# A change to a kernel

A Trainium2 kernel in raw Bass. Each change is traced through the code before it is run; then its result is given, and at the end why.

## The inputs

The reference program's inputs, by name, type and shape:

~~~text
x: float32 [625, 1024]
src: int32 [20000]
dst: int32 [20000]
edge_type_2: int32 [20000]
L0_gnn_ln_weight: float32 [1024]
L0_gnn_W_rel: float32 [2, 1024, 286]
L0_gnn_W_root: float32 [1024, 286]
L0_gnn_conv_bias: float32 [286]
L0_gnn_wo_weight: float32 [286, 1024]
L0_ffn_rW: float32 [1024, 8]
L0_ffn_rb: float32 [8]
L0_ffn_W1: float32 [8, 1024, 256]
L0_ffn_b1: float32 [8, 256]
L0_ffn_W2: float32 [8, 256, 1024]
L0_ffn_b2: float32 [8, 1024]
L0_ffn_sW1: float32 [2, 1024, 256]
L0_ffn_sb1: float32 [2, 256]
L0_ffn_sW2: float32 [2, 256, 1024]
L0_ffn_sb2: float32 [2, 1024]
~~~

## The kernel

This version passes the check below. Parts that the changes do not touch are left out, as marked.

~~~python
import concourse.bass as bass
from concourse import mybir
from contextlib import ExitStack
F32 = mybir.dt.float32
F32R = mybir.dt.float32r
F16 = mybir.dt.float16
I32 = mybir.dt.int32
U32 = mybir.dt.uint32
ALU = mybir.AluOpType
ACT = mybir.ActivationFunctionType
AX = mybir.AxisListType
class Tally:
# ... lines 13 to 20 left out
def program(nc, x, src, dst, rel, ln_w, w_rel, w_root, conv_b, wo, rw, rb, w1, b1, w2, b2, sw1, sb1, sw2, sb2, out):
    N, D = x.shape
    E = src.shape[0]
    R, _, F = w_rel.shape
    NE, _, HID = w1.shape
    NS = sw1.shape[0]
    NX = NE + NS
    P = 128
    T = -(-N // P)
    rows = [min(P, N - t * P) for t in range(T)]
    KD = D // P
    KH = HID // P
    NP = 628
    NL = NP // 2
    CE = 125
    CG = 4
    EG = CG * CE
    G = E // EG
# ... lines 39 to 43 left out
    NM = T * R * WD
# ... lines 45 to 50 left out
    DH = D // 2
    TOPK = 2
    NT = (TOPK * N + NE * (P - 1)) // P
    def row_parts(n):
        whole = n // 16 * 16
        return [(0, whole)] + ([(whole, n - whole)] if n > whole else [])
    ctx = ExitStack()
    with ctx:
        def sb(name, shape, dt=F32):
# ... lines 60 to 63 left out
        y_acc = sb("y_acc", [P, T, D])
        ident = sb("ident", [P, P])
        W_REL, W_ROOT, W_O = R * KD * F, KD * F, (2 * KF + 1) * D
        UNIT = KD * HID
# ... lines 68 to 85 left out
        sw2_hl = [[xt_flat[:, (2 * e + i) * UNIT:(2 * e + i + 1) * UNIT]
                   .rearrange("p (k n) -> p k n", k=KH) for i in range(2)] for e in range(NS)]
        B_GAP = 32
        KB = 2 * B_GAP + NX
        b2_hl = xt_flat[0:KB, 2 * NS * UNIT:2 * NS * UNIT + D]
        w_t = xt_flat[0:KB, 2 * NS * UNIT + D:2 * NS * UNIT + D + NP]
        ht_hl = [cut(ht_at + i * 2 * KH * NP, 2 * KH * NP).rearrange("p (q n) -> p q n", q=2 * KH) for i in range(2)]
# ... lines 93 to 98 left out
        big = sb("big", [P, max(T * R * ND, 6 * D)])
        a_t = big[:, 0:T * R * ND].rearrange("p (s r d) -> p s r d", s=T, r=R)
        xg = [big[:, 2 * UNIT + i * D:2 * UNIT + (i + 1) * D] for i in range(2)]
        NCG = 6
        cg = [big[:, i * D:(i + 1) * D] for i in range(NCG)]
        assert 2 * UNIT == 4 * D
# ... lines 105 to 107 left out
        tile = sb("tile", [P, (KF + 1) * D])
        wo_raw = tile[:, 0:KF * D].rearrange("p (k n) -> p k n", k=KF)
        tail_raw = tile[0:TAIL, KF * D:(KF + 1) * D]
        NXN = 3
        xn = [tile[:, i * D:(i + 1) * D] for i in range(NXN)]
        xg_t = tile[:, 0:D]
        h_act = [tile[:, D + i * HID:D + (i + 1) * HID].rearrange("p (m n) -> p m n", m=KH) for i in range(2)]
        sw2_raw = sb("sw2_raw", [P, UNIT])[:, :]
        h_in_at = D + 2 * HID + T * (P + NT)
        h_in = [tile[:, h_in_at + i * HID:h_in_at + (i + 1) * HID] for i in range(2)]
        assert h_in_at + 2 * HID <= (KF + 1) * D
        xrow = nc.dram_tensor("xrow", [N, D], F32).ap()
        yrow = nc.dram_tensor("yrow", [NT * P, D], F32).ap()
# ... lines 121 to 124 left out
        work = sb("work", [P, 2 * D])
        dst_f, src_f, rel_f = (work[0:G, i * EG:(i + 1) * EG] for i in range(3))
        dst_i, rel_i, src_i = (sw2_raw[0:G, i * EG:(i + 1) * EG].bitcast(I32) for i in range(3))
        assert 3 * EG <= UNIT
        N_SH, N_MH = 8, 5
        src_hot = [sw2_raw[0:CE, i * P * CG // 2:(i + 1) * P * CG // 2].bitcast(F16)
                   .rearrange("p (q k c) -> p q k c", q=CG // 2, c=2) for i in range(N_SH)]
        key_hot = [work[0:CE, i * NM * CG // 2:(i + 1) * NM * CG // 2].bitcast(F16)
                   .rearrange("p (q k c) -> p q k c", q=CG // 2, c=2) for i in range(N_MH)]
        assert N_SH * P * CG // 2 <= UNIT and N_MH * NM * CG // 2 <= 2 * D
        x3 = [work[:, i * D:(i + 1) * D] for i in range(2)]
        y_out = [work[:, i * D:(i + 1) * D] for i in range(2)]
        g_sb = [work[:, i * NP:(i + 1) * NP] for i in range(2)]
        late = sb("late", [P, D])
        iota_s = late[:, 0:P].bitcast(F16).rearrange("p (k c) -> p k c", c=2)
        iota_m = late[:, P:P + NM].bitcast(F16).rearrange("p (k c) -> p k c", c=2)
        idle = late[:, P + NM:P + NM + 256].bitcast(F16)
        assert P + NM + 256 <= D
# ... lines 143 to 149 left out
        EC = CG * G
        lo_t = mid[0:CE, 0:EC // 2].bitcast(F16).rearrange("p (g c) -> p g c", c=CG)
        v_t = mid[0:CE, EC // 2:EC].bitcast(F16).rearrange("p (g c) -> p g c", c=CG)
        hr_t, far_t, off_t, in_t = (mid[0:CE, (1 + i) * EC:(2 + i) * EC].rearrange("p (g c) -> p g c", c=CG)
                                    for i in range(4))
        hi_t = mid[0:CE, 4 * EC:5 * EC].bitcast(I32).rearrange("p (g c) -> p g c", c=CG)
# ... lines 156 to 160 left out
        NCOL = KD + NS * KH
# ... lines 162 to 164 left out
        b1_tile = sb("b1_tile", [P, KH, NT])
# ... lines 166 to 174 left out
        ends = sb("ends", [G, 2])
        d0_rows = sb("d0_rows", [G, P])
        over = sb("over", [G, 1])
        d0_b = sb("d0_b", [CE, G])
        d0_i = sb("d0_i", [1, G], I32)
        far_n = sb("far_n", [1, 2], I32)
        far_f = sb("far_f", [1, 2])
        w_base = sb("w_base", [CE, 1])
        far_d, far_m, far_u = (sb(f"far_{n}", [CE, CG]) for n in "dmu")
        far_v = sb("far_v", [CE, CG], F16)
# ... lines 185 to 194 left out
        hot = sb("hot", [P, 2, T, NE])
# ... lines 196 to 201 left out
        before = sb("before", [P, P], F16)
# ... lines 203 to 216 left out
        hot_lo = tile[:, D + 2 * HID:D + 2 * HID + T * P].bitcast(F16).rearrange("p (c n) -> p c n", c=2 * T)
        hot_hi = tile[:, D + 2 * HID + T * P:D + 2 * HID + T * (P + NT)].bitcast(F16).rearrange("p (c n) -> p c n", c=2 * T)
# ... lines 219 to 227 left out
        ps = [ctx.enter_context(nc.psum_tensor(f"ps{i}", [P, 2, 512], F32)) for i in range(4)]
# ... lines 229 to 243 left out
        s_b2lo = sem("s_btwolo")
# ... lines 245 to 276 left out
        s_fh = sem("s_farhot")
        s_fc = sem("s_farcount")
        s_fw = sem("s_farwindow")
        s_far = sem("s_far")
# ... lines 281 to 315 left out
        s_wts = sem("s_wts")
# ... lines 317 to 328 left out
        r_x = sem("r_x")
        r_u = sem("r_u")
        r_c = sem("r_c")
        r_h = sem("r_h")
        r_g = sem("r_g")
        r_hi = sem("r_hi")
        r_lo = sem("r_lo")
        r_w2hi = sem("r_wtwohi")
        r_w2lo = sem("r_wtwolo")
        r_d = sem("r_d")
        r_y = sem("r_y")
        f_y = sem("f_y")
        f_acc = sem("f_acc")
# ... lines 342 to 347 stand in the diff
        @block.sync
        def _(sp):
            def load_x(t):
                for at, n in row_parts(rows[t]):
                    sp.dma_start(y_acc[at:at + n, t, :], x[t * P + at:t * P + at + n, :]).then_inc(s_x[t], 16)
            def raw_free(n):
                sp.wait_ge(s_wlo[n - 2], KD)
            def load_rel(n):
                sp.dma_start(slot[n].rearrange("p (k f) -> p k f", k=KD),
                             w_rel[n].rearrange("(k p) f -> p k f", p=P)).then_inc(s_raw[n], 16)
            load_x(0)
            load_x(1)
            load_rel(0)
# ... lines 361 to 363 left out
            sp.dma_start(bias_row[:, :], conv_b.rearrange("(a n) -> a n", a=1).to_broadcast([P, F])).then_inc(s_convb, 16)
            raw_free(2)
            sp.dma_start(slot[0].rearrange("p (k f) -> p k f", k=KD),
                         w_root.rearrange("(k p) f -> p k f", p=P)).then_inc(s_raw[0], 16)
            sp.dma_start(rw_sb[:, :, :], rw.rearrange("(k p) e -> p k e", p=P)).then_inc(s_small, 16)
            sp.dma_start(rb_row[:, :], rb.rearrange("(a n) -> a n", a=1).to_broadcast([P, NE])).then_inc(s_small, 16)
            sp.wait_ge(s_xr, T)
            sp.dma_start(wo_raw, wo[0:KF * P, :].rearrange("(k p) n -> p k n", p=P)).then_inc(s_wo[0], 16)
            sp.wait_ge(s_tz, 1)
            for part in range(3):
                for at, n in row_parts(FT):
                    sp.dma_start(tail_raw[part * T_GAP + at:part * T_GAP + at + n],
                                 wo[KF * P + at:KF * P + at + n, :]).then_inc(s_wo[1], 16)
            sp.wait_ge(s_z, 1)
            for part in range(3):
                sp.dma_start(b2_raw[part * B_GAP:part * B_GAP + NE, :], b2).then_inc(s_b2, 16)
                sp.dma_start(b2_raw[part * B_GAP + NE:part * B_GAP + NX, :], sb2).then_inc(s_b2, 16)
            def keep_x3(t):
                sp.wait_ge(s_x3, t + 1)
                for at, n in row_parts(rows[t]):
                    sp.dma_start(xrow[t * P + at:t * P + at + n, :], x3[t % 2][at:at + n, :]).then_inc(s_x3d[t % 2], 16)
            def load_sw1(e):
                sp.dma_start(slot[1 - e][:, 0:UNIT].rearrange("p (k n) -> p k n", k=KD),
                             sw1[e].rearrange("(k p) n -> p k n", p=P)).then_inc(s_raw[1 - e], 16)
            def load_sw2(e):
                if e >= 1:
                    sp.wait_ge(s_lo, U_SW2 + e)
                sp.dma_start(sw2_raw.rearrange("p (k n) -> p k n", k=KH),
# ... lines 392 to 394 left out
            sp.wait_ge(s_slot1, 1)
            load_sw1(0)
            keep_x3(2)
            sp.wait_ge(s_agg, T)
# ... lines 399 to 401 left out
            def load_first_w1(e):
                sp.dma_start(big[:, e * UNIT:(e + 1) * UNIT].rearrange("p (k n) -> p k n", k=KD), w1v[e]) \
                    .then_inc(s_sp[e], 16)
            def load_first_w2(e):
                sp.wait_ge(s_lo, U_SW1 + NS - e)
                sp.dma_start(slot[e][:, 0:UNIT].rearrange("p (k n) -> p k n", k=KH), w2v[e]).then_inc(s_sp[e], 16)
# ... lines 408 to 414 left out
            for e in range(2):
                sp.wait_ge(s_sp[e], 32)
            sp.wait_ge(s_tab, 1)
            for i in range(NT):
                e = sp.value_load(tab[0:1, 0, i:i + 1], min_val=0, max_val=NE - 1)
                new = sp.value_load(tab[0:1, 1, i:i + 1], min_val=0, max_val=1)
                ring = sp.value_load(tab[0:1, 2, i:i + 1], min_val=0, max_val=1)
                if i >= 2:
                    sp.wait_ge(r_u, i - 1)
                sp.dma_start(big[:, bass.ds(ring * UNIT, UNIT)].rearrange("p (k n) -> p k n", k=KD),
                             w1v[bass.ds(e, 1)].rearrange("e p k n -> (e p) k n"), cond=new).then_inc(s_w1[i % 2], 16)
                if i >= 2:
                    sp.wait_ge(r_w2lo, i - 1)
                sp.dma_start(raw[:, bass.ds(ring * SLOT, UNIT)].rearrange("p (k n) -> p k n", k=KH),
# ... lines 429 to 439 stand in the diff
        gnn_units = [(kf2(slot[0], KD), rel_hl[0][:, 0], rel_hl[1][:, 0]),
                     (kf2(slot[1], KD), rel_hl[0][:, 1], rel_hl[1][:, 1]),
                     (kf2(slot[0], KD), root_hl[0], root_hl[1]),
                     (wo_raw, wo_hl[0], wo_hl[1]),
                     (tail_raw[2 * T_GAP:TAIL], wo_tail[2 * T_GAP:TAIL], wo_tail[2 * T_GAP:TAIL])]
        def unit_lo(eng, n):
            raw_v, hi_v, lo_v = gnn_units[n]
            eng.wait_ge(s_hi, n + 1 - NLN)
            eng.tensor_tensor(lo_v, raw_v, hi_v.bitcast(F32), ALU.subtract).then_inc(s_lo, 1)
        def weights_lo(eng, n):
            raw_v, hi_v, lo_v = gnn_units[n]
            for k in range(KD):
                eng.wait_ge(s_whi, n * KD + k + 1)
                ins = eng.scalar_tensor_tensor(lo_v[:, k], raw_v[:, k], col_t[:, k:k + 1], hi_v[:, k].bitcast(F32),
                                               ALU.mult, ALU.subtract)
# ... lines 455 to 458 left out
        def far_loops(eng):
            return (eng.value_load(far_n[0:1, 0:1], min_val=1, max_val=NW),
                    eng.value_load(far_n[0:1, 1:2], min_val=1, max_val=G))
        @block.gpsimd
        def _(pool):
# ... lines 464 to 471 left out
            k.mark(pool.iota(iota_s, [[1, P], [0, 2]], base=0, channel_multiplier=0,
                             allow_small_or_imprecise_dtypes=True))
            k.mark(pool.iota(iota_m, [[1, NM], [0, 2]], base=1, channel_multiplier=0,
# ... lines 475 to 479 left out
            k.mark(pool.memset(w_base[:, :], -float(WD)))
# ... lines 481 to 499 left out
            k.mark(pool.affine_select(out=before[:, :], in_=before[:, :], compare_op=ALU.is_ge, fill=0.0,
                                      base=-1, pattern=[[1, P]], channel_multiplier=-1))
            assert k.n == N_CONST
            cols = big.shape[1] // NZ
            assert NZ * cols == big.shape[1]
            def zero(first, last):
                for i in range(first, last):
                    pool.memset(big[:, i * cols:(i + 1) * cols], 0.0).then_inc(s_az, 1)
# ... lines 508 to 512 left out
            halves = minus_half[:, :].to_broadcast([P, T])
            def row_scales(tiles):
                n = tiles.stop - tiles.start
                pool.wait_ge(s_mv, tiles.stop)
                own.mark(pool.tensor_scalar(scale[:, tiles], variances[:, tiles], 1.0 + 1e-6, 1e-11, ALU.mult, ALU.add))
# ... lines 518 to 521 left out
            row_scales(slice(0, 3))
            zero(NZ // 2, NZ)
            row_scales(slice(3, T))
            own.mark(pool.tensor_scalar(rstd[:, :], variances, 1.0, 1e-5, ALU.mult, ALU.add))
# ... lines 526 to 528 left out
            own.mark(pool.tensor_scalar(rstd_1[:, :], rstd[:, :], 1.0, 1.0, ALU.mult, ALU.add))
# ... lines 530 to 532 left out
            def row_scale(t, n):
                r = rows[t]
                pool.wait_ge(s_mv, n + 1)
                own.mark(pool.tensor_scalar(rstd[0:r, t:t + 1], mv[0:r, t, 1:2], 1.0, 1e-5, ALU.mult, ALU.add))
# ... lines 537 to 550 left out
            pool.wait_ge(s_x3d[0], 16 * sum(len(row_parts(rows[t])) for t in range(0, T, 2)))
            pool.wait_ge(s_x3d[1], 16 * sum(len(row_parts(rows[t])) for t in range(1, T, 2)))
            pool.wait_ge(s_idx, 1)
            pool.wait_ge(s_agg, T)
            for i in range(NT):
                if i >= 2:
                    pool.wait_ge(r_t, i - 1)
                pool.indirect_dma_start(xg[i % 2], None, xrow, bass.IndirectOffsetOnAxis(tok_i[:, i:i + 1], 0)) \
# ... lines 559 to 562 left out
            for k in range(2 * T):
                t, j = k // 2, k % 2
                if k >= NCG:
                    pool.wait_ge(f_acc, 2 * (k - NCG) + 1)
                pool.indirect_dma_start(cg[k % NCG], None, yrow, bass.IndirectOffsetOnAxis(at_i[:, j, t:t + 1], 0)) \
                    .then_inc(s_cg[k % NCG], 16)
        def unit_views(e, second):
            return (kf2(sw2_raw, KH), *sw2_hl[e]) if second else (kf2(slot[1 - e][:, 0:UNIT], KD), *sw1_hl[e])
# ... lines 571 to 576 left out
        assert G + sum(LO_AT.values()) >= len(h_steps)
        def steps_of(g):
            def upto(g):
                return g + sum(n for at, n in LO_AT.items() if at <= g + 1)
            return h_steps[upto(g):upto(g + 1)]
        ACT_HOT = tuple(range(11, G, 2))
        def act_hots_upto(g):
            return sum(1 for a in ACT_HOT if a <= g)
        def count_bank(n):
            return ps[0][:, n % 2, 0:NM]
        def agg_views(t):
            bank = ps[2 + t % 2][0:rows[t]]
            half = (F + 1) // 2
            return bank[:, 0, 0:F], [[(0, bank[:, 1, 0:F + 1])],
                                     [(0, bank[:, 1, F + 1:F + 1 + half]), (half, bank[:, 0, F:2 * F + 1 - half])]]
# ... lines 592 to 600 left out
        def _(act):
            for to, frm, done in ((dst_i, dst, s_dst), (src_i, src, s_edge), (rel_i, rel, s_edge)):
                act.dma_start(to, frm.rearrange("(p e) -> p e", e=EG)).then_inc(done, 16)
# ... lines 604 to 610 left out
            def unit_hi(n):
                raw_v, hi_v, _ = gnn_units[n]
# ... lines 613 to 615 left out
                else:
                    raw_v, hi_v = tail_raw, wo_tail[0:TAIL]
                    act.wait_ge(s_wo[1], 16 * 3 * len(row_parts(FT)))
                act.activation(hi_v, raw_v, ACT.Copy).then_inc(s_hi, 1)
            def weights_hi(n, first=0, last=KD):
                raw_v, hi_v, _ = gnn_units[n]
# ... lines 622 to 624 left out
            def centre(t):
# ... lines 626 to 628 left out
                act.activation(xn[t % NXN][0:rows[t], :], y_acc[0:rows[t], t, :], ACT.Identity,
                               bias=mv[0:rows[t], t, 0:1], scale=-1.0).then_inc(s_n, 1)
            def stats_centre(t):
                r, row = rows[t], y_acc[0:rows[t], t, :]
                junk = xn[(t + 1) % NXN][0:r, :]
                act.wait_ge(s_x[t], 16 * len(row_parts(r)))
# ... lines 635 to 637 left out
                act.activation(mv[0:r, t, 0:1], sums[0:r, 0, t:t + 1], ACT.Copy, scale=1.0 / D).then_inc(s_sum, 1)
# ... lines 639 to 644 left out
                act.activation(mv[0:r, t, 1:2], sums[0:r, 1, t:t + 1], ACT.Copy, scale=1.0 / D).then_inc(s_mv, 1)
# ... lines 646 to 656 left out
            def add_normed(t):
                act.activation(y_acc[0:rows[t], t, :], y_acc[0:rows[t], t, :], ACT.Identity,
# ... lines 659 to 672 left out
            def src_distance(i):
                g = ACT_HOT[i]
                if g >= N_SH:
                    act.wait_ge(s_cnt, g - N_SH + 1)
                for c in range(CG):
                    ins = act.activation(src_hot[g % N_SH][:, c // 2, :, c % 2], iota_s[0:CE, :, 0], ACT.Abs,
                                         bias=neg_lo[:, g, c:c + 1])
                ins.then_inc(s_dist, 1)
            def src_hots(i):
                act.wait_ge(s_dist, i + 1)
                hot = src_hot[ACT_HOT[i] % N_SH]
                act.activation(hot, hot, ACT.Relu, bias=1.0, scale=-1.0).then_inc(s_shot, 1)
# ... lines 685 to 695 left out
            act.activation(neg_lo, lo_t, ACT.Copy, scale=-1.0).then_inc(s_neg, 1)
# ... lines 697 to 715 left out
            def split_hi(e, second):
                raw_v, hi_v, _ = unit_views(e, second)
# ... lines 718 to 722 left out
            def rows_out(t):
# ... lines 724 to 728 left out
                act.activation(x3[t % 2][0:r, :], y_acc[0:r, t, :], ACT.Identity,
# ... lines 730 to 759 left out
            def hidden(q):
                act.wait_ge(f_h, q + 1)
                if q < 2:
                    act.wait_ge(s_x3d[q], 16 * sum(len(row_parts(rows[t])) for t in range(q, T, 2)))
# ... lines 764 to 768 left out
            def hidden_hi(q):
                act.wait_ge(f_m, q + 1)
                act.activation(ht_hl[0][:, q, :], g_sb[q % 2], ACT.Copy).then_inc(f_hi, 1)
# ... lines 772 to 777 left out
            def tile_gelu(i):
# ... lines 779 to 783 left out
                for m in range(KH):
# ... lines 785 to 793 left out
            def w2_hi(i, ring):
# ... lines 795 to 797 left out
                act.activation(w2_hl[i % 2][0], raw[:, bass.ds(ring * SLOT, UNIT)].rearrange("p (k n) -> p k n", k=KH),
# ... lines 799 to 815 left out
            for i in range(NT):
# ... lines 817 to 824 left out
                if i in SW2_AT:
                    split_hi(SW2_AT.index(i), True)
                if i == 5:
                    act.wait_ge(s_b2, 96)
                    act.activation(b2_hl, b2_raw, ACT.Copy).then_inc(s_b2hi, 1)
        @block.vector
        def _(dve):
# ... lines 832 to 835 left out
            def stats(t, n, ready, value):
                r = rows[t]
                dve.wait_ge(ready, value)
                for h in range(2):
                    v.mark(dve.bn_stats(st[0:r, h, :], y_acc[0:r, t, h * 512:(h + 1) * 512]))
# ... lines 841 to 843 left out
            def split_rows_lo(t, n):
                dve.wait_ge(s_xhi, n + 1)
                cols = slice(t * P, t * P + rows[t])
                dve.tensor_tensor(xt[:, 1, :, cols], ps_rows(n)[:, :, 0:rows[t]],
                                  xt[:, 0, :, cols].bitcast(F32), ALU.subtract).then_inc(s_xlo, 1)
            def groups():
                dve.wait_ge(s_kt, 1)
                dve.wait_ge(s_const, N_CONST)
                parts = [ps[3][0:CE, 1, n * EC:(n + 1) * EC].rearrange("p (c g) -> p g c", c=CG) for n in range(3)]
                dst_p, src_p, rel_p = parts
                d0_v = d0_b[:, :].rearrange("p (g a) -> p g a", a=1).to_broadcast([CE, G, CG])
                v.mark(dve.tensor_copy(d0_b[:, :], ps[2][0:CE, 1, 0:G]))
                step(dve.tensor_copy(hi_t, src_p))
                step(dve.tensor_scalar(hi_t, hi_t, 7, None, ALU.arith_shift_right))
                v.mark(dve.scalar_tensor_tensor(lo_t, hi_t, -float(P), src_p, ALU.mult, ALU.add))
                v.mark(dve.scalar_tensor_tensor(hr_t, hi_t, float(R), rel_p, ALU.mult, ALU.add))
                step(dve.tensor_scalar(far_f[:, :], ps[2][0:1, 1, G:G + 2], 1.0, None, ALU.min))
                v.mark(dve.tensor_scalar(far_n[:, 0:1], far_f[:, 0:1], float(NW - 1), 1.0, ALU.mult, ALU.add))
                v.mark(dve.tensor_scalar(far_n[:, 1:2], far_f[:, 1:2], float(G - 1), 1.0, ALU.mult, ALU.add))
                v.mark(dve.tensor_copy(d0_i[:, :], d0_b[0:1, :]))
                step(dve.tensor_tensor(off_t, dst_p, d0_v, ALU.subtract))
                v.mark(dve.tensor_scalar(in_t, off_t, float(WD), None, ALU.is_ge))
                step(dve.scalar_tensor_tensor(hr_t, hr_t, float(WD), off_t, ALU.mult, ALU.add))
                step(dve.scalar_tensor_tensor(far_t, dst_p, 1e3, in_t, ALU.add, ALU.mult))
                v.mark(dve.tensor_scalar(far_t, far_t, -1e3, None, ALU.add))
                step(dve.tensor_scalar(in_t, off_t, float(WD), None, ALU.is_lt))
                step(dve.scalar_tensor_tensor(v_t, hr_t, 1.0, in_t, ALU.add, ALU.mult))
                dve.tensor_tensor(hr_t, hr_t, off_t, ALU.subtract).then_inc(s_grp, 1)
            def stats_x(t):
                stats(t, t, s_x[t], 16 * len(row_parts(rows[t])))
            dve.wait_ge(s_ident, 1)
            stats_x(0)
            stats_x(1)
            dve.wait_ge(s_dst, 16)
            step(dve.tensor_copy(dst_f, dst_i))
            v.mark(dve.tensor_reduce(ends[:, 0:1], dst_f, AX.X, ALU.min))
            step(dve.tensor_reduce(ends[:, 1:2], dst_f, AX.X, ALU.max))
            v.mark(dve.scalar_tensor_tensor(over[:, :], ends[:, 0:1], float(WD), ends[:, 1:2], ALU.add, ALU.is_le))
            dve.tensor_copy(d0_rows[:, :], ends[:, 0:1].to_broadcast([G, P])).then_inc(s_kf, 1)
            split_rows_lo(0, 0)
            dve.wait_ge(s_colt, 1)
            weights_lo(dve, 0)
            split_rows_lo(1, 1)
# ... lines 887 to 898 stand in the diff
            def add_counts(n, at):
                part = a_t[:, :, :, bass.ds(at, WD)]
                return dve.tensor_tensor(part, part, count_bank(n).rearrange("p (s r d) -> p s r d", s=T, r=R), ALU.add)
            def first_dst(g):
                return dve.value_load(d0_i[0:1, g:g + 1], min_val=0, max_val=N - 1)
            def add_group(g, at):
                dve.wait_ge(s_cnt, g + 1)
                if g == 0:
                    dve.wait_ge(s_az, NZ)
                else:
                    dve.wait_ge(s_add, g)
                add_counts(g, at).then_inc(s_add, 1)
            LAG = 3
            assert LAG < N_MH
# ... lines 913 to 918 stand in the diff
                        weights_lo(dve, 2)
                    else:
                        split_rows_lo(3 + at // 2, 3 + at // 2)
                if g < G:
                    hots(g, lo_t[:, g, :], v_t[:, g, :], g not in ACT_HOT).then_inc(s_hot, 1)
# ... lines 924 to 930 stand in the diff
                dve.tensor_scalar(w_base[:, :], w_base[:, :], float(WD), None, ALU.add).then_inc(s_fw, 1)
                with dve.Fori(0, members) as g:
                    dve.wait_ge(s_fw, w + 1)
# ... lines 934 to 949 stand in the diff
            dve.wait_ge(s_rw, 1)
            dve.tensor_tensor(rw_hl[:, :, 1, :], rw_sb[:, :, :], rw_hl[:, :, 0, :].bitcast(F32),
                              ALU.subtract).then_inc(s_rw, 1)
            for n in range(NLN, NG):
                unit_lo(dve, n)
            def split_lo(e, second):
                raw_v, hi_v, lo_v = unit_views(e, second)
                dve.wait_ge(s_hi, (U_SW2 if second else U_SW1) + e + 3 - NLN)
                dve.tensor_tensor(lo_v, raw_v, hi_v.bitcast(F32), ALU.subtract).then_inc(s_lo, 1)
            def elu_lo(t):
                dve.wait_ge(s_yhi, t + 1)
                r, mids = rows[t], slice(T_GAP, T_GAP + FT)
                dve.tensor_tensor(yt_hl[1][:, :, 0:r], yt_bank(t)[:, 0:KF, 0:r],
                                  yt_hl[0][:, :, 0:r].bitcast(F32), ALU.subtract)
                dve.tensor_tensor(yt_tail[mids, 0:r], yt_bank(t)[mids, KF, 0:r],
                                  yt_tail[mids, 0:r].bitcast(F32), ALU.subtract).then_inc(s_ylo, 1)
            def add_output(t):
# ... lines 967 to 969 left out
                dve.tensor_tensor(y_acc[0:r, t, :], y_acc[0:r, t, :],
                                  ps[0][0:r, :, :].rearrange("p a n -> p (a n)"), ALU.add).then_inc(s_x2, 1)
            def add_last_output():
                t, r = T - 1, rows[-1]
                dve.wait_ge(s_xh, T)
                for h in range(2):
                    half = y_acc[0:r, t, h * DH:(h + 1) * DH]
                    if h == 0:
                        dve.wait_ge(s_oh, 1)
                        step(dve.tensor_tensor(half, half, ps[0][0:r, h, :], ALU.add))
                    else:
                        dve.wait_ge(s_o, T)
                        dve.tensor_tensor(half, half, ps[0][0:r, h, :], ALU.add).then_inc(s_x2, 1)
# ... lines 983 to 989 left out
            for s in range(T + 2):
# ... lines 991 to 997 left out
                if s < T:
# ... lines 999 to 1005 left out
                    step(dve.scalar_tensor_tensor(z_sb[0:r, :], root_o, scale[0:r, s:s + 1], bias_row[0:r, :],
                                                  ALU.mult, ALU.add))
                    step(dve.reciprocal(inv[0:r, :], cnt[0:r, :]))
                    for k in range(R):
                        for at, o in agg_o[k]:
                            n = min(at + o.shape[1], F) - at
                            v.mark(dve.scalar_tensor_tensor(z_sb[0:r, at:at + n], o[:, 0:n], inv[0:r, k:k + 1],
                                                            z_sb[0:r, at:at + n], ALU.mult, ALU.add))
# ... lines 1014 to 1018 left out
                    dve.scalar_tensor_tensor(y_sb[0:r, 0:KF * P], e_sb[0:r, 0:KF * P], -1.0, z_sb[0:r, 0:KF * P],
                                             ALU.add, ALU.add)
                    dve.scalar_tensor_tensor(
                        y_tails[0:r], e_sb[0:r, KF * P:F].rearrange("p (a n) -> p a n", a=1).to_broadcast(copies), -1.0,
                        z_sb[0:r, KF * P:F].rearrange("p (a n) -> p a n", a=1).to_broadcast(copies), ALU.add, ALU.add)
                    dve.scalar_tensor_tensor(y_last[0:r], e_sb[0:r, KF * P:F], -1.0, z_sb[0:r, KF * P:F],
                                             ALU.add, ALU.add).then_inc(s_y, 1)
# ... lines 1026 to 1037 left out
            for n in range(2):
                for t0, t1, r in ((0, whole, P), (whole, T, rows[whole])):
                    c = ps[1][0:r, 0, 0:2 * T * NE].rearrange("p (t n e) -> p t n e", t=T, n=2)[:, t0:t1, n, :]
                    other = rb_row[0:r, :].rearrange("p (a e) -> p a e", a=1).to_broadcast([r, t1 - t0, NE]) \
                        if n == 0 else gate[0:r, t0:t1, :]
                    v.mark(dve.tensor_tensor(gate[0:r, t0:t1, :], c, other, ALU.add))
# ... lines 1044 to 1051 left out
            step(dve.tensor_tensor(one_hot[:, :, :, :],
                                   top_f[:, :, :].rearrange("p t (j a) -> p j t a", a=1).to_broadcast([P, 2, T, NE]),
                                   e_idx[:, :].rearrange("p (a b e) -> p a b e", a=1, b=1).to_broadcast([P, 2, T, NE]),
                                   ALU.is_equal))
            dve.tensor_tensor(mask[:, :, :], one_hot[:, 0], one_hot[:, 1], ALU.add).then_inc(s_mask, 1)
            dve.tensor_tensor(gd[:, :], top[:, :, 1], top[:, :, 0], ALU.subtract).then_inc(s_gd, 1)
            dve.wait_ge(s_pos, 1)
            counts = ps[1][:, 1, T * NE:(T + 1) * NE]
            step(dve.tensor_scalar(n_tok[:, :], counts, float(P - 1), None, ALU.add))
            step(dve.tensor_scalar(n_til[:, :], n_tok[:, :], 7, None, ALU.arith_shift_right))
            step(dve.tensor_tensor_scan(til_end[:, :], ones_f[:, 0:NE], n_til[:, :], 0.0, ALU.mult, ALU.add))
            step(dve.tensor_tensor(til_at[:, :], til_end[:, :], n_til[:, :], ALU.subtract))
            step(dve.scalar_tensor_tensor(
                place[:, :, :], til_at[:, :].rearrange("p (a e) -> p a e", a=1).to_broadcast([P, T, NE]), float(P),
                ps[1][:, 1, 0:T * NE].rearrange("p (t e) -> p t e", t=T), ALU.mult, ALU.add))
            step(dve.tensor_tensor(place_2[:, :, :, :], one_hot[:, :, :, :],
                                   place[:, :, :].rearrange("p (a t) e -> p a t e", a=1).to_broadcast([P, 2, T, NE]),
                                   ALU.mult))
            step(dve.tensor_reduce(at_f[:, :, :], place_2[:, :, :, :], AX.X, ALU.add))
# ... lines 1071 to 1073 left out
            v.mark(dve.tensor_tensor(
                hot_lo[:, :, :], iota_p[:, :].rearrange("p (a n) -> p a n", a=1).to_broadcast([P, 2 * T, P]),
                at_lo[:, :, :].rearrange("p j (t a) -> p (j t) a", a=1).to_broadcast([P, 2 * T, P]), ALU.is_equal))
            step(dve.tensor_tensor(
                hot_hi[:, :, :], iota_t[:, :].rearrange("p (a n) -> p a n", a=1).to_broadcast([P, 2 * T, NT]),
                at_hi[:, :, :].rearrange("p j (t a) -> p (j t) a", a=1).to_broadcast([P, 2 * T, NT]), ALU.is_equal))
            for j in range(2):
                ins = dve.tensor_tensor(hot_hi[:, j * T:(j + 1) * T, :], hot_hi[:, j * T:(j + 1) * T, :],
                                        token[:, :].rearrange("p (t a) -> p t a", a=1).to_broadcast([P, T, NT]),
                                        ALU.mult)
                ins.then_inc(s_hl, 1)
            step(dve.tensor_tensor(is_past[:, :, :],
                                   til_end[0:NE, :].rearrange("p (a e) -> p a e", a=1).to_broadcast([NE, NT, NE]),
                                   iota_t[0:NE, :].rearrange("p (i a) -> p i a", a=1).to_broadcast([NE, NT, NE]),
                                   ALU.is_le))
            step(dve.tensor_reduce(til_e[:, :], is_past[:, :, :], AX.X, ALU.add))
            step(dve.tensor_scalar(til_e[:, :], til_e[:, :], float(NE - 1), None, ALU.min))
            dve.tensor_scalar(til_hot[:, :], til_e[:, :], e_row[:, :], None, ALU.is_equal).then_inc(s_eh, 1)
# ... lines 1092 to 1094 left out
            step(dve.tensor_tensor_scan(til_run[:, :], ones_f[0:1, :], til_new[:, :], -1.0, ALU.mult, ALU.add))
# ... lines 1096 to 1103 left out
            dve.tensor_copy(b1_tile[:, :, :], ps[1][:, 1, 96:96 + KH * NT].rearrange("p (m n) -> p m n", m=KH)) \
# ... lines 1105 to 1107 left out
            def hidden_scale(q):
                dve.wait_ge(f_g, q + 1)
                dve.tensor_scalar(g_sb[q % 2], g_sb[q % 2], 1.0 / NS, None, ALU.mult).then_inc(f_m, 1)
            def hidden_lo(q):
                dve.wait_ge(f_hi, q + 1)
                dve.tensor_tensor(ht_hl[1][:, q, :], g_sb[q % 2], ht_hl[0][:, q, :].bitcast(F32),
                                  ALU.subtract).then_inc(f_lo, 1)
# ... lines 1115 to 1120 left out
            step(dve.tensor_scalar(gs[:, :], ge[:, :], 1.0, None, ALU.add))
            step(dve.reciprocal(pr[:, 0, :], gs[:, :]))
            step(dve.tensor_tensor(pr[:, 1, :], pr[:, 0, :], ge[:, :], ALU.mult))
            for j in range(2):
                pj = pr[:, j, :].rearrange("p (t a) -> p t a", a=1).to_broadcast([P, T, NE])
                v.mark(dve.tensor_tensor(hot[:, j], one_hot[:, j], pj, ALU.mult))
            dve.wait_ge(s_v, v.n)
            for at in (0, 2 * B_GAP):
                v.mark(dve.memset(w_sb[:, :, at + NE:at + NX], 1.0 / NS))
                v.mark(dve.tensor_tensor(w_sb[:, :, at:at + NE], hot[:, 0], hot[:, 1], ALU.add))
            dve.wait_ge(s_v, v.n)
            step(dve.tensor_copy(w_hi[:, :, :], w_sb[:, :, 0:NX]))
            dve.tensor_tensor(w_sb[:, :, B_GAP:B_GAP + NX], w_sb[:, :, 0:NX], w_hi[:, :, :].bitcast(F32),
                              ALU.subtract).then_inc(s_w, 1)
            for q in range(2, 4):
                hidden_scale(q)
            def tile_lo(i):
                dve.wait_ge(r_hi, i + 1)
                dve.tensor_tensor(hh[i % 2][1], h_act[i % 2], hh[i % 2][0].bitcast(F32), ALU.subtract).then_inc(r_lo, 1)
            def w2_lo(i, ring):
                dve.wait_ge(r_w2hi, i + 1)
                dve.tensor_tensor(w2_hl[i % 2][1], raw[:, bass.ds(ring * SLOT, UNIT)].rearrange("p (k n) -> p k n", k=KH),
                                  w2_hl[i % 2][0].bitcast(F32), ALU.subtract).then_inc(r_w2lo, 1)
# ... lines 1144 to 1161 left out
            for i in range(NT):
# ... lines 1163 to 1165 left out
                    w2_lo(i + 1, ring)
                    tile_lo(i + 1)
                keep_y(i)
                if i - 1 in SW2_AT:
                    split_lo(SW2_AT.index(i - 1), True)
                if i == 6:
                    dve.wait_ge(s_b2hi, 1)
                    dve.tensor_tensor(b2_hl[2 * B_GAP:KB], b2_raw[2 * B_GAP:KB, :], b2_hl[2 * B_GAP:KB].bitcast(F32),
                                      ALU.subtract).then_inc(s_b2lo, 1)
            dve.wait_ge(s_wt, 1)
            dve.tensor_copy(w_t[:, 0:N], ps[1][0:KB, :, :].rearrange("p a n -> p (a n)")[:, 0:N]).then_inc(s_wts, 1)
            def add_routed(k):
# ... lines 1178 to 1184 stand in the diff
                t, h = block_of(b)
                dve.wait_ge(f_y, b + 1)
# ... lines 1187 to 1195 stand in the diff
                n = 3 * len(parts)
                k = 0
                for (lh, ll), (rh, rl) in parts:
                    for a, b in ((lh, rh), (lh, rl), (ll, rh)):
                        ins = pe.matmul(out_ap, a, b, start=start and k == 0, stop=stop and k == n - 1)
                        k += 1
                return ins
            def rows_t(source, ready, t, n):
                pe.wait_ge(ready, t + 1)
                if n >= 2:
                    pe.wait_ge(s_xlo, 1 if n == 2 else n)
                for k in range(KD):
                    ins = pe.transpose(ps_rows(n)[:, k, 0:rows[t]], source[t % len(source)][0:rows[t], k * P:(k + 1) * P],
                                       ident[0:rows[t], 0:rows[t]])
                ins.then_inc(s_xr, 1)
            def keep_busy(n):
                for _ in range(n):
# ... lines 1213 to 1225 left out
            for n, v in enumerate((dst_f, src_f, rel_f)):
                for j in range(CG):
                    c = (CG * n + j) * G
                    pe.transpose(ps[3][0:CE, 1, c:c + G], v[:, j * CE:(j + 1) * CE], ident[0:G, 0:G])
            pe.matmul(ps[2][:, 1, 0:G], d0_rows[:, :], ident[0:G, 0:G], start=True, stop=True)
            pe.matmul(ps[2][0:1, 1, G:G + 2], over[:, :], ones_f[0:G, 0:2], start=True, stop=True).then_inc(s_kt, 1)
            def project(t, r):
                cols = slice(t * P, t * P + rows[t])
                for k in range(KD):
                    pe.wait_ge(s_wlo[r], k + 1)
                    ins = hilo(ps[h_bank(t)][0:rows[t], r, 0:F],
                               [((xt[:, 0, k, cols], xt[:, 1, k, cols]), (rel_hl[0][:, r, k], rel_hl[1][:, r, k]))],
# ... lines 1238 to 1249 left out
            def root_step(k):
# ... lines 1251 to 1253 left out
                cols = slice(0, rows[0])
                hilo(agg_views(0)[0], [((xt[:, 0, k, cols], xt[:, 1, k, cols]), (root_hl[0][:, k], root_hl[1][:, k]))],
                     start=k == 0, stop=k == KD - 1)
            def project_steps(g):
                for t, r, k in steps_of(g):
# ... lines 1259 to 1264 left out
                    cols = slice(t * P, t * P + rows[t])
                    ins = hilo(ps[h_bank(t)][0:rows[t], r, 0:F],
                               [((xt[:, 0, k, cols], xt[:, 1, k, cols]), (rel_hl[0][:, r, k], rel_hl[1][:, r, k]))],
# ... lines 1268 to 1270 left out
            def count(n):
                for c in range(CG):
                    ins = pe.matmul(count_bank(n), src_hot[n % N_SH][:, c // 2, :, c % 2],
                                    key_hot[n % N_MH][:, c // 2, :, c % 2],
                                    start=c == 0, stop=c == CG - 1)
                return ins
            for g in range(G):
# ... lines 1278 to 1287 left out
            def count_far():
                windows, members = far_loops(pe)
                with pe.Fori(0, windows) as w:
                    with pe.Fori(0, members) as g:
                        pe.wait_ge(s_fh, w * G + g + 1)
                        count(G).then_inc(s_fc, 1)
            def root(t, whole=True):
                if t >= 2:
                    pe.wait_ge(s_ylo, t - 1)
                cols = slice(t * P, t * P + rows[t])
                return hilo(agg_views(t)[0], [((xt[:, 0, k, cols], xt[:, 1, k, cols]), (root_hl[0][:, k], root_hl[1][:, k]))
                                       for k in range(KD)], start=whole, stop=whole)
            def aggregate(t, r, tiles, start=True, stop=True, part=slice(0, 2)):
                cols = slice(t * P, t * P + rows[t])
                for at, o in agg_views(t)[1][r][part]:
                    for s in tiles:
                        ins = pe.matmul(o, a_t[0:rows[s], s, r, cols], h_rel[s][0:rows[s], r, at:at + o.shape[1]],
# ... lines 1305 to 1313 left out
            def output(t):
# ... lines 1315 to 1319 left out
                for h in range(2):
                    cols = slice(h * DH, (h + 1) * DH)
                    hilo(ps[0][0:rows[t], h, :], [((yt_hl[0][:, k, 0:rows[t]], yt_hl[1][:, k, 0:rows[t]]),
                                                   (wo_hl[0][:, k, cols], wo_hl[1][:, k, cols])) for k in range(KF)],
                         stop=False)
                    ins = pe.matmul(ps[0][0:rows[t], h, :], yt_tail[0:TAIL, 0:rows[t]], wo_tail[0:TAIL, cols],
# ... lines 1326 to 1336 left out
            def up_half(e, m, a, first=0, last=KD):
                return hilo(hidden_bank(KH * e + m)[:, a, 0:NL],
# ... lines 1339 to 1343 left out
            for s in range(T - 1):
# ... lines 1345 to 1353 left out
                if s == 1:
                    aggregate(s, 1, slot0 + slot1, part=slice(0, 1))
# ... lines 1356 to 1359 left out
                aggregate(s, 1, slot0 + slot1, part=slice(1 if s == 1 else 0, 2)).then_inc(s_agg, 1)
# ... lines 1361 to 1364 left out
            for bank in banks:
                pe.matmul(bank, zeros[:, 0:rows[-1]], zeros[:, :], start=True, stop=False)
# ... lines 1367 to 1374 left out
            for bank in banks:
                ins = pe.matmul(bank, zeros[:, 0:rows[-1]], zeros[:, :], start=False, stop=True)
# ... lines 1377 to 1424 left out
            for m in range(KH):
# ... lines 1426 to 1435 left out
            def tile_up(i, ring):
# ... lines 1437 to 1440 left out
                for k in range(KD):
                    ins = pe.matmul(ps[1][:, i % 2, 0:HID], xg_t[:, k * P:(k + 1) * P],
                                    big[:, bass.ds(ring * UNIT + k * HID, HID)], start=k == 0, stop=k == KD - 1)
                ins.then_inc(r_u, 1)
            def tile_hidden(i):
                pe.wait_ge(r_c, i + 1)
                for m in range(KH):
                    ins = pe.transpose(ps[1][:, i % 2, HID + m * P:HID + (m + 1) * P], h_in[i % 2][:, m * P:(m + 1) * P], ident[:, :])
                ins.then_inc(r_h, 1)
            def tile_down(i):
# ... lines 1451 to 1454 left out
                for h in range(2):
                    ins = hilo(down_bank(i)[:, h, :], [((hh[i % 2][0][:, m, :], hh[i % 2][1][:, m, :]),
                                                 (w2_hl[i % 2][0][:, m, h * DH:(h + 1) * DH],
                                                  w2_hl[i % 2][1][:, m, h * DH:(h + 1) * DH])) for m in range(KH)])
# ... lines 1459 to 1478 left out
                    tile_up(i + 1, ring)
                if i + 2 < NT:
                    tile_rows(i + 2)
                if i + 1 < NT:
                    tile_hidden(i + 1)
                tile_down(i)
            pe.wait_ge(s_w, 1)
            pe.wait_ge(r_g, NT)
            for t in range(T):
                ins = pe.transpose(ps[1][:, :, :].rearrange("p a n -> p (a n)")[0:KB, t * P:t * P + rows[t]],
                                   w_sb[0:rows[t], t, :], ident[0:rows[t], 0:rows[t]])
            ins.then_inc(s_wt, 1)
# ... lines 1491 to 1512 stand in the diff
       "L0_ffn_sW1", "L0_ffn_sb1", "L0_ffn_sW2", "L0_ffn_sb2"]
def kernel(**inputs):
    import numpy as np
    import concourse.bacc as bacc
    from concourse.bass_utils import run_bass_kernel_spmd
    nc = bacc.Bacc("TRN2", target_bir_lowering=False, num_devices=1)
    arrays, args = {}, []
    for name in INS:
        a = np.ascontiguousarray(inputs[name])
        arrays[f"in_{name}"] = a
        args.append(nc.dram_tensor(f"in_{name}", a.shape, mybir.dt.from_np(a.dtype), kind="ExternalInput").ap())
    out = nc.dram_tensor("out", inputs["x"].shape, F32, kind="ExternalOutput").ap()
    program(nc, *args, out)
    return run_bass_kernel_spmd(nc, [arrays], core_ids=[0]).results[0]["out"]
~~~

## The check

Each version is built for the chip and then run in the instruction-level simulator with its race detector on. The run must end, and the outputs must be finite and agree with the reference within bounds. A version can fail by a data race, a semaphore race, a deadlock, NaN or inf, wrong values, a read of memory that it has not written, or a refusal by the build. The simulator fills memory that was never written with NaN and refuses most reads of bytes that still belong to an earlier tile.

## Change 1, to the kernel above

~~~diff
--- before.py
+++ after.py
@@ -342,6 +342,7 @@
         s_out = sem("s_out")
         NG, NLN = 5, 3
         SW2_AT = (1, NT - 3)
+        LAST_COLS = (slice(0, DH), slice(DH, DH + DH // 2), slice(DH + DH // 2, D))
         NLO = NG - 2
         U_SW1, U_SW2 = NLO, NLO + NS
         block = ctx.enter_context(nc.Block())
@@ -429,11 +430,13 @@
                              w2v[bass.ds(e, 1)].rearrange("e p k n -> (e p) k n"), cond=new).then_inc(s_w2[i % 2], 16)
                 if i == SW2_AT[1] - 1:
                     load_sw2(1)
-            for t in range(T):
-                sp.wait_ge(f_acc, 4 * t + 4)
+            pieces = [(t, 4 * t + 4, slice(0, D)) for t in range(T - 1)] \
+                + [(T - 1, 4 * T - 1 + n, cols) for n, cols in enumerate(LAST_COLS)]
+            for t, done, cols in pieces:
+                sp.wait_ge(f_acc, done)
                 for at, n in row_parts(rows[t]):
-                    sp.dma_start(out[t * P + at:t * P + at + n, :], y_acc[at:at + n, t, :]).then_inc(s_out, 16)
-            sp.wait_ge(s_out, 16 * sum(len(row_parts(r)) for r in rows))
+                    sp.dma_start(out[t * P + at:t * P + at + n, cols], y_acc[at:at + n, t, cols]).then_inc(s_out, 16)
+            sp.wait_ge(s_out, 16 * sum(len(row_parts(rows[t])) for t, _, _ in pieces))
         N_CONST, NZ = 18, 6
         def kf2(v, n):
             return v.rearrange("p (k n) -> p k n", k=n)
@@ -887,12 +890,12 @@
             groups()
             weights_lo(dve, 1)
             split_rows_lo(2, 2)
+            def compare(hot, columns, index):
+                shape = [CE, CG // 2, columns.shape[1], 2]
+                return dve.tensor_tensor(
+                    hot, columns[0:CE].rearrange("p (q k) c -> p q k c", q=1).to_broadcast(shape),
+                    index.rearrange("p (q a c) -> p q a c", a=1, c=2).to_broadcast(shape), ALU.is_equal)
             def hots(n, lo, key, both=True):
-                def compare(hot, columns, index):
-                    shape = [CE, CG // 2, columns.shape[1], 2]
-                    return dve.tensor_tensor(
-                        hot, columns[0:CE].rearrange("p (q k) c -> p q k c", q=1).to_broadcast(shape),
-                        index.rearrange("p (q a c) -> p q a c", a=1, c=2).to_broadcast(shape), ALU.is_equal)
                 if both:
                     compare(src_hot[n % N_SH], iota_s, lo)
                 return compare(key_hot[n % N_MH], iota_m, key)
@@ -913,6 +916,8 @@
             dve.wait_ge(s_grp, 1)
             starts = []
             for g in range(G + LAG):
+                if g == G + 1:
+                    windows, members = far_loops(dve)
                 if g in LO_AT:
                     at = list(LO_AT).index(g)
                     if at == 1:
@@ -924,7 +929,6 @@
                     starts.append(first_dst(g))
                 if g >= LAG:
                     add_group(g - LAG, starts[g - LAG])
-            windows, members = far_loops(dve)
             dve.wait_ge(s_add, G)
             FAR_OPS = 6
             with dve.Fori(0, windows) as w:
@@ -934,16 +938,16 @@
                     done = (w * G + g) * FAR_OPS
                     far, hr = (t[:, bass.ds(g, 1), :].rearrange("p a c -> p (a c)") for t in (far_t, hr_t))
                     dve.tensor_scalar(far_d[:, :], far, w_base[:, :], None, ALU.subtract).then_inc(s_far, 1)
-                    dve.wait_ge(s_far, done + 1)
-                    dve.tensor_scalar(far_m[:, :], far_d[:, :], 0.0, None, ALU.is_ge).then_inc(s_far, 1)
-                    dve.scalar_tensor_tensor(far_u[:, :], far_d[:, :], 1.0, hr, ALU.add, ALU.add).then_inc(s_far, 1)
-                    dve.wait_ge(s_far, done + 3)
+                    dve.tensor_scalar(far_m[:, :], far, w_base[:, :], 0.0, ALU.subtract, ALU.is_ge).then_inc(s_far, 1)
+                    dve.wait_ge(s_far, done + 2)
                     dve.scalar_tensor_tensor(far_m[:, :], far_d[:, :], float(WD), far_m[:, :],
                                              ALU.is_lt, ALU.mult).then_inc(s_far, 1)
+                    dve.scalar_tensor_tensor(far_u[:, :], far_d[:, :], 1.0, hr, ALU.add, ALU.add).then_inc(s_far, 1)
                     dve.wait_ge(s_far, done + 4)
                     dve.tensor_tensor(far_v[:, :], far_u[:, :], far_m[:, :], ALU.mult).then_inc(s_far, 1)
+                    compare(src_hot[G % N_SH], iota_s, lo_t[:, bass.ds(g, 1), :].rearrange("p a c -> p (a c)"))
                     dve.wait_ge(s_far, done + 5)
-                    hots(G, lo_t[:, bass.ds(g, 1), :].rearrange("p a c -> p (a c)"), far_v[:, :]).then_inc(s_fh, 1)
+                    compare(key_hot[G % N_MH], iota_m, far_v[:, :]).then_inc(s_fh, 1)
                     dve.wait_ge(s_fc, w * G + g + 1)
                     add_counts(G, w * WD).then_inc(s_far, 1)
             dve.memset(far_u[:, :], 0.0).then_inc(s_at, 1)
@@ -1178,7 +1182,7 @@
                 t, j = k // 2, k % 2
                 r = rows[t]
                 dve.wait_ge(s_cg[k % NCG], 16 * (k // NCG + 1))
-                dve.wait_ge(f_acc, 2 * k)
+                dve.wait_ge(f_acc, 2 * k if k < 2 * T - 1 else 2 * k - 1)
                 dve.scalar_tensor_tensor(y_acc[0:r, t, :], cg[k % NCG][0:r, :], pr[0:r, j, t:t + 1], y_acc[0:r, t, :],
                                          ALU.mult, ALU.add).then_inc(f_acc, 1)
             def add_block(b):
@@ -1187,9 +1191,17 @@
                 dve.wait_ge(f_acc, 2 * b + 1)
                 dve.tensor_tensor(y_acc[0:rows[t], t, h * DH:(h + 1) * DH], y_acc[0:rows[t], t, h * DH:(h + 1) * DH],
                                   ps[2 + b % 4 // 2][0:rows[t], b % 2, :], ALU.add).then_inc(f_acc, 1)
-            for b in range(2 * T):
+            for b in range(2 * T - 2):
                 add_routed(b)
                 add_block(b)
+            add_routed(2 * T - 2)
+            add_routed(2 * T - 1)
+            for n, cols in enumerate(LAST_COLS):
+                dve.wait_ge(f_y, 2 * T - 1 + n)
+                dve.wait_ge(f_acc, 4 * T - 2 + n)
+                bank = ps[2 + (2 * T - 2) % 4 // 2][0:rows[-1], :, :].rearrange("p a n -> p (a n)")
+                dve.tensor_tensor(y_acc[0:rows[-1], T - 1, cols], y_acc[0:rows[-1], T - 1, cols], bank[:, cols],
+                                  ALU.add).then_inc(f_acc, 1)
         @block.tensor
         def _(pe):
             def hilo(out_ap, parts, start=True, stop=True):
@@ -1491,22 +1503,27 @@
             pe.wait_ge(s_lo, U_SW2 + NS)
             pe.wait_ge(f_lo, 2 * KH)
             pe.wait_ge(r_x, NT)
+            def shared_down(o, t, cols):
+                tokens = slice(t * P, t * P + rows[t])
+                hilo(o, [((ht_hl[0][:, KH * e + m, tokens], ht_hl[1][:, KH * e + m, tokens]),
+                          (sw2_hl[e][0][:, m, cols], sw2_hl[e][1][:, m, cols]))
+                         for e in range(NS) for m in range(KH)], stop=False)
+                if t == 0 and cols.start == 0:
+                    pe.wait_ge(s_wts, 1)
+                    pe.wait_ge(s_b2lo, 1)
+                pe.matmul(o, w_t[:, tokens], b2_hl[:, cols], start=False, stop=True).then_inc(f_y, 1)
             for b in range(2 * T):
                 t, h = block_of(b)
-                cols = slice(t * P, t * P + rows[t])
                 o = ps[2 + b % 4 // 2][0:rows[t], b % 2, :]
                 if b >= 4:
                     pe.wait_ge(f_acc, 2 * (b - 4) + 2)
                 elif b == 2:
                     pe.wait_ge(r_y, NT)
-                hilo(o, [((ht_hl[0][:, KH * e + m, cols], ht_hl[1][:, KH * e + m, cols]),
-                          (sw2_hl[e][0][:, m, h * DH:(h + 1) * DH], sw2_hl[e][1][:, m, h * DH:(h + 1) * DH]))
-                         for e in range(NS) for m in range(KH)], stop=False)
-                if b == 0:
-                    pe.wait_ge(s_wts, 1)
-                    pe.wait_ge(s_b2lo, 1)
-                pe.matmul(o, w_t[:, t * P:t * P + rows[t]], b2_hl[:, h * DH:(h + 1) * DH],
-                          start=False, stop=True).then_inc(f_y, 1)
+                if b < 2 * T - 1:
+                    shared_down(o, t, slice(h * DH, (h + 1) * DH))
+                else:
+                    for cols in LAST_COLS[1:]:
+                        shared_down(o[:, cols.start - DH:cols.stop - DH], t, cols)
     return nc
 INS = ["x", "src", "dst", "edge_type_2", "L0_gnn_ln_weight", "L0_gnn_W_rel", "L0_gnn_W_root", "L0_gnn_conv_bias",
        "L0_gnn_wo_weight", "L0_ffn_rW", "L0_ffn_rb", "L0_ffn_W1", "L0_ffn_b1", "L0_ffn_W2", "L0_ffn_b2",
~~~

### Trace

1. The diff, hunk by hunk.
 - `LAST_COLS`: columns 0:DH, DH:3DH/2 and 3DH/2:D.
 - sync: the output DMAs become `pieces`, waiting on `f_acc`; the last row block leaves in three column pieces; the `s_out` total changes.
 - vector: `compare` moves out of `hots`.
 - vector: `far_loops(dve)` moves into the group loop at `g == G + 1`.
 - vector: the far loop is reordered over `far_d`, `far_m`, `far_u`, `far_v`, `src_hot[G % N_SH]` and `key_hot[G % N_MH]`, with `s_far` and `s_fh`.
 - vector: `add_routed` gets a new wait for the last k; the last two blocks become two routed adds and three column adds out of `ps[2 + (2 * T - 2) % 4 // 2]`.
 - tensor: `shared_down` is factored out; the last block is computed as two 256-column pieces, each incrementing `f_y`.

2. Sizes. `2 * UNIT == 4 * D` with `UNIT = KD * HID` and `KD = D // P` gives HID = 256 and KH = 2. The `bn_stats` halves of 512 give D = 1024 and DH = 512. `NP = 628` with `N <= NP` makes T = 5 plausible, with 116 rows in the last block. `LAST_COLS` is then 0:512, 512:768, 768:1024.

3. Is `f_acc` still consistent? Blocks b = 0..7 each add 2. Block 0 waits 0 then 1, block 4 waits 8 then 9, and block 7 leaves 16. `add_routed(8)`: 8 < 9, so it waits 16 and leaves 17. `add_routed(9)` waits 2*9-1 = 17 and leaves 18. The column adds wait 4T-2+n = 18, 19, 20 and leave 19, 20, 21. Sync waits 4, 8, 12, 16 for the full row blocks and 19, 20, 21 for the pieces, which matches each completing add. All increments come from the vector queue, each behind a wait on the previous value, so no other increment can meet them.

4. Other `f_acc` waiters. gpsimd at k = 9 waits 2*(9-6)+1 = 7, reached after `add_routed(3)`. The tensor queue at b = 9 waits 2*5+2 = 12, reached after block 5. Both come before the changed tail, and neither closes a cycle.

5. `f_y`: nine blocks give 9 = 2T-1, then the two pieces give 10 and 11. The adds wait 9, 10 and 11. No deadlock.

6. `s_out`: each piece issues `len(row_parts(rows[t]))` DMAs of 16, and the final sum runs over the same `pieces`. Piece 0's DMA reads `y_acc` columns 0:512 while the vector engine writes 512:768. The bytes are disjoint, and the wait on 19 covers the write of 0:512.

7. Are the column views right? For b = 8, `o = ps[2][.., 0, :]`; for b = 9, b % 4 // 2 = 0, so `o = ps[2][.., 1, :]`. The flattened `bank[:, 512:768]` is bank 1, columns 0:256, and `o[:, cols.start - DH:cols.stop - DH]` is the same range. `block_of` is left out, but the old output wait `4 * t + 4` fits two blocks per row block in order. Each add has one PSUM input and one SBUF input, with a 4-byte output, which the Trainium skill allows.

8. Does the third piece's start destroy the second? `hilo` gives start=True on its first matmul into bank 1, columns 256:512. The skill's PSUM page says that this clears the written bits of the whole bank over the written quadrants, and leaves the data. Columns 0:256 are already stopped and get no further accumulation, so their values stay.

9. May the vector engine read bank 1 while the tensor engine writes it? After piece two, `.then_inc(f_y, 1)` makes 10. The tensor queue goes straight into the next pass of `for cols in LAST_COLS[1:]`, with no wait: inside `shared_down` the only waits are guarded by `t == 0 and cols.start == 0`. It writes `ps[2][0:116, 1, 256:512]` with NS*KH*3 + 1 matmuls. The vector engine at n = 1 needs `f_y` >= 10 and `f_acc` >= 19, then reads `ps[2][0:116, 1, 0:256]`. Nothing orders that read against the third piece's matmuls; the wait for 11 stands only before the n = 2 add.

10. Do they meet in time? With NS = 2 the third piece is 13 matmuls of 256 columns, over a microsecond at about 107 ns each at best. The n = 0 add covers 512 PSUM columns, about 0.6 microseconds, and can start at `f_y` = 9, before the 13 matmuls of piece two. It is therefore normally done by `f_y` = 10, and the n = 1 read starts at once, under piece three. The bytes are disjoint, but bank and quadrants are the same. The PSUM page says that such a pair raises a collision even for disjoint columns, and that waits must guard the bank, not the address.

11. Does the old code avoid this? The old last block wrote all of bank 1 before its single `f_y` increment, and `add_last_output` splits exactly at the bank (`ps[0][0:r, h, :]`). Reuse of a bank waited `f_acc` for b-4. The n = 0 read here is in bank 0 while bank 1 is written, so it is clean.

12. Far loop counts: `far_d` 1, `far_m` 2, wait done+2, `far_m` 3, `far_u` 4, wait done+4, `far_v` 5, wait done+5, `add_counts` 6 = `FAR_OPS`. `far_u` and the second `far_m` read `far_d` after done+2. `far_v` reads `far_m` and `far_u` after done+4. The previous trip's `a_t` write is count `done`, covered by done+2.

13. `far_m` is now (far - w_base) >= 0, the same as before from `far_d`; `w_base` is a [CE, 1] fp32 scalar, ordered by `s_fw`. The early `src_hot` compare overwrites a slot last read by `count(G)`, closed by the previous trip's `dve.wait_ge(s_fc, ...)`; the first trip is closed by the `s_cnt` waits in `add_group`. The key compare increments `s_fh` after the src compare on the same FIFO queue, as `hots` did.

14. `far_loops` at `g == G + 1`: LAG = 3 makes that trip exist. `far_n` was written in `groups`, and `dve.wait_ge(s_grp, 1)` stands before the loop. Two more registers are live beside a few starts, with no limit in sight.

15. Weighing. Counts, values and the far loop close. The one open place is the vector read of bank 1, columns 0:256, against the unordered matmuls into columns 256:512 of the same bank. It is met on the ordinary schedule at the very end. The remaining doubt is whether the race detector works by bank or only by bytes; by bytes the version would pass. The forecast is a PSUM bank conflict.

Verdict before the run: it fails with a data race (chance of passing: 40 in 100).

### Result

The version failed with a data race.

~~~text
PsumBankConflict: PSUM bank conflict (core 0): DVE READ(ps2) and the earlier PE WRITE(ps2) both use PSUM bank 5, partitions 0-31, and nothing orders them: the earlier instruction is PE instruction #1723 and engine DVE is only synchronized with PE instructions through #1710.
Prior Instruction I-6829 :  PE Matmult out=[dt.float32@ps2_set+768:[[1024, 113], [1, 256]]] in=[dt.float32r@xt_set+8960:[[10048, 74], [1, 256]], dt.float32r@xt_set+9728:[[10048, 74], [1, 113]]] start_tensor_calc=False stop_tensor_calc=True tile_size=(128, 128) tile_position=(0, 0)  update:S[f_y]++1
Current Instruction I-3727 : DVE TensorTensor wait:S[f_acc]>=19 out=[dt.float32@y_acc_set+4608:[[5120, 113], [1, 256]]] in=[dt.float32@y_acc_set+4608:[[5120, 113], [1, 256]], dt.float32@ps2_set+512:[[1024, 113], [1, 256]]] op=AluOpType.add  update:S[f_acc]++1
~~~

## Trying a fix

Step 9 found it: the DVE add behind `f_acc` >= 19 reads `ps2_set+512` while PE #1723, thirteen past #1710, writes `ps2_set+768`, both bank 5. Moving piece three to block 6's bank, behind that block's add, separates them and keeps the overlap.

~~~diff
--- before.py
+++ after.py
@@ -1200,6 +1200,7 @@
                 dve.wait_ge(f_y, 2 * T - 1 + n)
                 dve.wait_ge(f_acc, 4 * T - 2 + n)
-                bank = ps[2 + (2 * T - 2) % 4 // 2][0:rows[-1], :, :].rearrange("p a n -> p (a n)")
-                dve.tensor_tensor(y_acc[0:rows[-1], T - 1, cols], y_acc[0:rows[-1], T - 1, cols], bank[:, cols],
+                b = (2 * T - 2, 2 * T - 1, 2 * T - 4)[n]
+                bank = ps[2 + b % 4 // 2][0:rows[-1], b % 2, 0:cols.stop - cols.start]
+                dve.tensor_tensor(y_acc[0:rows[-1], T - 1, cols], y_acc[0:rows[-1], T - 1, cols], bank,
                                   ALU.add).then_inc(f_acc, 1)
         @block.tensor
@@ -1523,6 +1524,7 @@
                     shared_down(o, t, slice(h * DH, (h + 1) * DH))
                 else:
-                    for cols in LAST_COLS[1:]:
-                        shared_down(o[:, cols.start - DH:cols.stop - DH], t, cols)
+                    shared_down(o[:, 0:DH // 2], t, LAST_COLS[1])
+                    pe.wait_ge(f_acc, 2 * (b - 3) + 2)
+                    shared_down(ps[2 + (b - 3) % 4 // 2][0:rows[t], (b - 3) % 2, 0:DH // 2], t, LAST_COLS[2])
     return nc
 INS = ["x", "src", "dst", "edge_type_2", "L0_gnn_ln_weight", "L0_gnn_W_rel", "L0_gnn_W_root", "L0_gnn_conv_bias",
~~~

Piece three now writes `ps[3]` bank 0 after `f_acc` >= 14, the count left by block 6's add, its last reader. Block 7 reads bank 1, and the n = 1 add reads `ps[2]`. The n = 2 add still waits for `f_y` >= 11. The new wait closes no cycle, since block 6 needs only `f_y` >= 7. The counts stay the same. The remaining risk is a fault in the final output pieces that the first failure hid. Chance of passing: 90 in 100.

The patched version passed the check.

The run confirms that moving piece three to another bank, behind that bank's last reader, removes the conflict and that the output pieces hid no second fault in the simulator; the patched version was not run on a chip. The patch cures the fault: the n = 1 add may still run beside piece three. Piece three now waits for `f_acc` >= 14, where the failing version waited only for 12; the new bank needs this wait, because block 6's add reads it. No run tested the far-loop hunk alone.

## Why change 1 failed

Two engines on PSUM must be ordered by bank and quadrant, disjoint columns included; the message and the Trainium skill's PSUM page agree on this. Before the change, the whole half-block was written before its single `f_y` increment, and reuse of the bank waited on `f_acc`. By the same page a real overlap on a chip raises the collision error and can return wrong data (not run).

The trace in hindsight. Step 9 decided it, and step 10's count of 13 matmuls holds. Step 10 leaves out that the n = 0 add also waits for `f_acc` >= 18, which comes after both routed adds. Its "normally done by `f_y` = 10" therefore does not follow, and neither does the "ordinary schedule" of step 15. The message shows a missing order, not an overlap in time.

Step 2 is false in "with 116 rows in the last block": the operands show 113 partitions. Step 9 repeats the slip in `ps[2][0:116, 1, 256:512]` and `ps[2][0:116, 1, 0:256]`, where 0:113 is meant. The slip does not touch the finding. Recounted, the `f_acc` values 16 to 21 and the `f_y` values 9, 10 and 11 hold.

The result settles the doubt in step 15, whether the checker goes by bank or only by bytes: it goes by bank.

Step 7 leaned on the left-out `block_of`, and step 14 guessed that registers suffice. The patched version keeps the far-loop changes and passes.

To carry over. When a matmul output is split so that another engine can read the first piece early, check that the next piece lies in a different PSUM bank or in different 32-partition quadrants, or waits for that read; disjoint columns of one bank in the same quadrants are not enough.
